# A change to a kernel

A Trainium2 kernel in raw Bass. Each change is traced through the code before it is run; then its result is given, and at the end why.

## The inputs

From the reference program:

~~~python
kernel_name = 'mk_recurrent_d1_jaxref_r8_8d5eb6'
~~~

The reference program's inputs, by name, type and shape:

~~~text
L0_attn_hidden_states: float32 [2, 1024, 512]
L0_attn_W_in: float32 [2048, 512]
L0_attn_conv_w: float32 [1024, 4]
L0_attn_conv_b: float32 [1024]
L0_attn_W_x: float32 [64, 1024]
L0_attn_W_dt: float32 [1024, 32]
L0_attn_b_dt: float32 [1024]
L0_attn_A_log: float32 [1024, 16]
L0_attn_D: float32 [1024]
L0_attn_W_out: float32 [512, 1024]
L0_ffn_gate_w: float32 [512, 8]
L0_ffn_expert_w: float32 [8, 512, 512]
~~~

## The kernel

This version passes the check below. Parts that the changes do not touch are left out, as marked.

~~~python
from contextlib import ExitStack
import concourse.bass as bass
from concourse import mybir
F32 = mybir.dt.float32
I32 = mybir.dt.int32
ALU = mybir.AluOpType
ACT = mybir.ActivationFunctionType
AX_X = mybir.AxisListType.X
P = 128
BATCH, SEQ, H = 2, 1024, 512
D_IN, N, K, R, E = 1024, 16, 4, 32, 8
TOK = BATCH * SEQ
TC = 512
NCH = TOK // TC
PER_ROW = SEQ // TC
NT = D_IN // P
HK = H // P
TT = TC // P
NG = 4
NQ = N // NG
CH = P // NG
NR = P // CH
UNITS = NR * NQ
SSM = R + 2 * N
ONES_ROW = 64
RMS_EPS, LN_EPS = 1e-6, 1e-5
LNEXP, SILU = "natural_log_exp_and_others", "silu_and_others"
# ... lines 28 to 34 stand in the diff
SLOT_STEPS = {2: (0, 1, 2), 3: (3, 4), 4: (5, 6), 5: (7, 8), 6: (9, 10, 11), 7: (12, 13, 14)}
# ... lines 36 to 38 left out
def slots_at(c, t):
    return (SLOT_STEPS if c < NCH - 1 else LAST_SLOT_STEPS).get(t, ())
def early_x(c, t):
    return EARLY_X.get(t) if c < NCH - 1 else None
def late_x(c, t):
    return LATE_X.get(t) if c < NCH - 1 else None
# ... lines 45 to 48 left out
def kept_states(m):
    c, rest = divmod(m, NQ * NT)
# ... lines 51 to 57 stand in the diff
        def ps(name, *shape):
            return ctx.enter_context(nc.psum_tensor(name, [P, *shape], F32))
        def sem(name):
            return ctx.enter_context(nc.semaphore(name))
        xnT = sb("xnT", HK, TOK)
        drive = sb("drive", RING, NR, TC)
        rep = sb("rep", 2, NR, 2, TC)
# ... lines 65 to 71 stand in the diff
        eps = sb("eps", 1)
        xy = sb("xy", 2, NT, TC)
        gate = sb("gate", TC)
        moe = sb("moe", TT, H)
        b_all, c_all = sb("b_all", NQ, TC), sb("c_all", NQ, TC)
# ... lines 77 to 83 stand in the diff
        x_slot = sb("x_slot", H)
        xT_slot = sb("xT_slot", HK, P)
        y_slot = sb("y_slot", H)
        res = sb("res", H)
# ... lines 88 to 90 left out
        ident = sb("ident", P)
        stack = sb("stack", CH)
# ... lines 93 to 107 left out
        consts = spare[3][:, 0:2 * P + SLOTS]
        before, ones, slot_no = consts[:, 0:P], consts[:, P:2 * P], consts[:, 2 * P:2 * P + SLOTS]
        r1, r2, e1, e2, e_no = (spare[3][:, lo:lo + n] for lo, n in ((288, 16), (304, 16), (320, 16), (336, 16), (352, 60)))
# ... lines 111 to 117 stand in the diff
            return sc[:, 2, :] if j < NT and j % 2 else x_ps[:, :]
        def out_bank(c, i):
# ... lines 120 to 132 stand in the diff
        s_c = [sem(f"s_c{q}") for q in range(NQ)]
        s_rep = [sem(f"s_rep{a}") for a in range(2)]
        s_wo = [sem("s_wo0"), sem("s_wo1")]
        s_res = sem("s_res")
        s_out = sem("s_out")
        id_zero, id_ok = sem("id_zero"), sem("id_ok")
        stack_ok = sem("stack_ok")
        a_exp, a_ok = sem("a_exp"), sem("a_ok")
# ... lines 141 to 155 left out
        scaled, comb_ok = sem("scaled"), sem("comb_ok")
# ... lines 157 to 160 left out
        g_mm, g_ok = sem("g_mm"), sem("g_ok")
# ... lines 162 to 169 stand in the diff
        sum_ok = sem("sum_ok")
        gated = sem("gated")
        f_mm, f_ev = sem("f_mm"), sem("f_ev")
        moe_ok = sem("moe_ok")
        o_mm, o_mul, o_add = sem("o_mm"), sem("o_mul"), sem("o_add")
        x_t = x.rearrange("(n p) h -> n p h", p=P)
# ... lines 176 to 185 left out
        def rep_landed(eng, k):
            eng.wait_ge(s_rep[k % 2], REP * (k // 2 + 1))
        @block.sync
        def _(sp):
# ... lines 190 to 193 left out
            for dst, src in ((a_neg[:, :], a_log), (w_ssm[:, :, :], wxp), (w_gate[:, :, :], gate_w),
# ... lines 195 to 197 left out
                sp.dma_start(dst, src).then_inc(s_const, 16)
            for g in range(1, NCH):
                for i in range(TT):
                    sp.dma_start(x_in[:, g * TT + i, :], x_t[g * TT + i]).then_inc(s_x[g], 16)
            def load_w_g(n):
# ... lines 203 to 219 stand in the diff
                sp.dma_start(order[c].rearrange("(p j) o -> p (j o)", p=P),
                             slot_tok[:, SLOTS * c:SLOTS * (c + 1)]).then_inc(s_zero, 16)
            for k in range(16):
                sp.wait_ge(xn_ok, k + 1)
                sp.dma_start(xn_rows[P * k:P * (k + 1), :], x_in[:, k, :]).then_inc(s_xn, 16)
            def load_order(c):
                sp.wait_ge(s_scat, 16 * 2 * TT * (c + 1))
                sp.dma_start(slot_tok[:, SLOTS * c:SLOTS * (c + 1)],
                             order[c].rearrange("(j p) o -> p (j o)", p=P),
                             allow_slow_non_contiguous=True).then_inc(s_list, 16)
            def load_expert(c, j):
                if j >= 2:
                    sp.wait_ge(f_mm, SLOTS * c + j - 1)
                row = sp.value_load(e_row[0:1, SLOTS * c + j:SLOTS * c + j + 1], min_val=0, max_val=P * (E - 1))
                sp.dma_start(w_ring[:, j % 2, :, :], w_rows[bass.ds(row, P), :, :]).then_inc(s_wr[j % 2], 16)
            def load_w_out(c):
                sp.wait_ge(f_mm, SLOTS * (c + 1))
                for slot, half in ((1, 0), (0, 1)):
                    sp.dma_start(w_ring[:, slot, :, :], wring[E + half]).then_inc(s_wr[slot], 16)
            def store_slot(c, j):
# ... lines 240 to 261 stand in the diff
                if c:
                    sp.wait_ge(drive_ok, NQ * (NT * c - 1) + q + 1)
                spread_rows(c, q, 0, b_all, s_b)
            def spread_c(c, q):
                if c:
                    m = NQ * (NT * c - 1) + q
                    sp.wait_ge(low_ok, m + 1)
                    high_done(sp, m)
                spread_rows(c, q, N, c_all, s_c)
            def store(c, i):
                k = TT * c + i
                sp.wait_ge(o_add, k + 1)
                sp.dma_start(out_t[k], moe[:, i, :]).then_inc(s_out, 16)
# ... lines 275 to 287 stand in the diff
            for q in range(NQ):
                spread_c(0, q)
            load_order(0)
            load_expert(0, 0)
            load_expert(0, 1)
# ... lines 293 to 341 stand in the diff
                                     wring[E + half]).then_inc(s_wo[half], 16)
# ... lines 343 to 349 left out
        def _(pool):
# ... lines 351 to 355 left out
            def put_in_order(c, lo, hi):
                for k in range(TT * c + lo, TT * c + hi):
                    for row in (row1, row2):
                        pool.indirect_dma_start(order[c][:, :], bass.IndirectOffsetOnAxis(ap=row[:, k:k + 1], axis=0),
                                                tok_ids[:, k:k + 1], None).then_inc(s_scat, 16)
# ... lines 361 to 367 stand in the diff
                    pool.wait_ge(s_list, 16 * (c + 1))
                pool.indirect_dma_start(x_slot[:, :], None, xn_rows[:, :],
                                        bass.IndirectOffsetOnAxis(ap=slot_tok[:, m:m + 1], axis=0)).then_inc(s_gx, 16)
            def gather_pairs(c, lo, hi):
                if lo == 0:
                    pool.wait_ge(s_ys, 16 * SLOTS * (c + 1))
# ... lines 374 to 380 left out
            def drives(m):
# ... lines 382 to 393 left out
            def high_products(m):
# ... lines 395 to 398 left out
                pool.wait_ge(scan_ok, NR * (m + 1))
# ... lines 400 to 403 left out
                pool.tensor_tensor(drive[:, m % RING, 2:4, :], drive[:, m % RING, 2:4, :],
                                   c_all[:, q:q + 1, :].broadcast_to([P, 2, TC]), ALU.mult).then_inc(pool_ok, 1)
            def add_residual(c, i):
                k = TT * c + i
                pool.wait_ge(o_mul, k + 1)
                pool.wait_ge(s_res, 16 * (k + 1) if c < NCH - 1 else 16 * TT * NCH)
                pool.tensor_tensor(moe[:, i, :], moe[:, i, :], residual(c, i), ALU.add).then_inc(o_add, 1)
            pool.wait_ge(slot_ok, 1)
            pool.wait_ge(s_const, 16 * 9)
            pool.wait_ge(s_zero, 16 * NCH)
# ... lines 414 to 416 left out
            drives(1)
            for n in range(TILES):
# ... lines 419 to 454 stand in the diff
                add_residual(NCH - 1, i)
        @block.scalar
        def _(act):
            links = [0]
            act.preload_act_table_set(LNEXP)
            def link(ins):
                links[0] += 1
                ins.then_inc(act_link, 1)
                act.wait_ge(act_link, links[0])
# ... lines 464 to 468 left out
            def copy_x(j):
# ... lines 470 to 479 left out
                act.activation(x_bank(j), x_pad[:, 0:TC], ACT.Identity, scale=cw[:, t * K:t * K + 1],
                               bias=cb[:, t:t + 1]).then_inc(tap_ok, 1)
# ... lines 482 to 504 left out
            act.copy(logit_T[:, :], f_ps[:, :]).then_inc(lgT_ok, 1)
            for t in range(2, NT):
                copy_x(t)
                silu_x(t)
# ... lines 509 to 533 stand in the diff
                c, t = divmod(n, NT)
# ... lines 535 to 542 left out
            def decays(m, h):
# ... lines 544 to 559 left out
                for r in (2 * h, 2 * h + 1):
                    lo = column(t, q, r)
                    act.activation(sc[:, r, :], rep[:, n % 2, r, 0, :], ACT.Exp,
                                   scale=a_neg[:, lo:lo + 1]).then_inc(decay_ok, 1)
            def copy_slot_T(c, j):
                m = SLOTS * c + j
                act.wait_ge(xt_mm, m + 1)
                if m:
                    act.wait_ge(f_mm, m)
                act.copy(xT_slot[:, :, :], f_ps[:, :].rearrange("p (k t) -> p k t", k=HK)).then_inc(xt_ev, 1)
            def copy_slot_y(c, j):
                m = SLOTS * c + j
                act.wait_ge(f_mm, m + 1)
                if m:
                    act.wait_ge(s_ys, 16 * m)
                act.copy(y_slot[:, :], f_ps[:, :]).then_inc(f_ev, 1)
            def diagonal(n):
                if n:
# ... lines 578 to 587 stand in the diff
                for i in range(TT):
                    act.wait_ge(s_pair[i], 16 * 2 * (c + 1))
                    act.activation(moe[:, i, :], moe[:, i, :], ACT.Copy,
                                   scale=p1[:, TT * c + i:TT * c + i + 1]).then_inc(scaled, 1)
            def silu_moe(c, lo, hi):
                act.wait_ge(comb_ok, TT * c + hi)
                act.activation(moe[:, lo:hi, :], moe[:, lo:hi, :], ACT.Silu).then_inc(moe_ok, hi - lo)
            def rms(c):
                act.wait_ge(ssm_mm, c + 1)
# ... lines 597 to 635 stand in the diff
                silu_gate(n)
# ... lines 637 to 681 stand in the diff
                silu_moe(NCH - 1, i, i + 1)
        @block.vector
        def _(dve):
            links = [0]
            def link(ins):
                links[0] += 1
                ins.then_inc(dve_link, 1)
                dve.wait_ge(dve_link, links[0])
# ... lines 690 to 698 left out
            def variances(chunks):
# ... lines 700 to 710 left out
                dve.tensor_scalar(nv[:, lo:hi], mv[:, lo:hi, 1], LN_EPS, None, ALU.add).then_inc(ln_v, 1)
            def normalise(count, lo, hi):
                dve.wait_ge(ln_r, count)
                newton(nv[:, lo:hi], nr[:, lo:hi], nt_[:, lo:hi])
                for k in range(lo, hi):
                    dve.tensor_scalar(x_in[:, k, :], x_in[:, k, :], mv[:, k, 0:1], nr[:, k:k + 1],
                                      ALU.subtract, ALU.mult).then_inc(xn_ok, 1)
# ... lines 718 to 724 stand in the diff
# ... lines 725 to 814 left out
# ... lines 815 to 833 stand in the diff
                c, t = divmod(n, NT)
# ... lines 835 to 839 left out
                for r in (2 * h, 2 * h + 1):
                    lo = column(t, q, r)
                    to = drive[:, m % RING, r, :] if h and q in POOL_QUADS else sc[:, r, :]
                    dve.wait_ge(decay_ok, NR * m + r + 1)
                    dve.tensor_tensor_scan(to, sc[:, r, :], drive[:, m % RING, r, :],
                                           state[:, lo:lo + 1] if follows else 0.0,
                                           ALU.mult, ALU.add).then_inc(scan_ok, 1)
            def products(m, h):
                n, q = divmod(m, NQ)
                c, t = divmod(n, NT)
                dve.wait_ge(scan_ok, NR * m + 2 * h + 2)
                if t == 0 and h == 0:
                    dve.wait_ge(s_c[q], 16 * (c + 1))
# ... lines 853 to 862 stand in the diff
                c, t = divmod(n, NT)
                dve.wait_ge(sum_ok, NQ * (n + 1))
                dve.wait_ge(g_ok, n + 1)
                dve.tensor_tensor(xy[:, c % 2, t, :], y_ps[:, :], gate[:, :], ALU.mult).then_inc(gated, 1)
            def combine(c):
                for i in range(TT):
                    k = TT * c + i
                    dve.wait_ge(scaled, k + 1)
                    dve.scalar_tensor_tensor(out=moe[:, i, :], in0=second[i], scalar=p2[:, k:k + 1], in1=moe[:, i, :],
                                             op0=ALU.mult, op1=ALU.add).then_inc(comb_ok, 1)
            def out_tile(c, i):
                k = TT * c + i
                dve.wait_ge(o_mm, k + 1)
                dve.wait_ge(moe_ok, k + 1)
# ... lines 877 to 883 stand in the diff
                if c:
                    dve.wait_ge(s_bc0, 16 * c)
                    dve.wait_ge(dt_mm, NT * c)
# ... lines 887 to 930 stand in the diff
                out_tile(NCH - 1, i)
        @block.tensor
        def _(pe):
# ... lines 934 to 966 left out
            def next_x(j):
                c, t = divmod(j, NT)
                pe.wait_ge(s_wx, 16 * (j - NT + 1))
                pe.wait_ge(x_ok, j)
                if t == 0:
                    pe.wait_ge(dtin_ok, c)
                    if c >= 2:
                        pe.wait_ge(o_mul, TT * (c - 1))
                project_x(j, lambda h: w_x[:, h, :])
            def add_ssm(c, t):
                pe.wait_ge(x_ok, NT * c + t + 1)
                mm = pe.matmul(dt_ps[0:SSM, :], w_ssm[:, t, :], xy[:, c % 2, t, :], start=(t == 0), stop=(t == NT - 1))
                if t == NT - 1:
                    mm.then_inc(ssm_mm, 1)
            def means_of(c):
                pe.wait_ge(sq_ok, c + 1)
                pe.wait_ge(x_ok, NT * (c + 1))
                pe.matmul(x_ps[0:SSM, :], mean_w[0:SSM, :], t_e[0:SSM, :], start=True, stop=True).then_inc(mean_mm, 1)
            def step_sizes(k):
                c, t = divmod(k, NT)
                if t == 0:
                    pe.wait_ge(dtin_ok, c + 1)
# ... lines 989 to 1017 stand in the diff
            def expert(c, j):
                m = SLOTS * c + j
# ... lines 1020 to 1032 left out
            def sums(m):
                pe.wait_ge(low_ok, m + 1)
                high_done(pe, m)
                for r in range(NR):
                    last = pe.matmul(y_ps[CH * r:CH * (r + 1), :], stack[:, :], drive[:, m % RING, r, :],
                                     start=False, stop=(m % NQ == NQ - 1))
                last.then_inc(sum_ok, 1)
            def out_tile(c, i, lo=0, hi=NT):
                k = TT * c + i
# ... lines 1042 to 1052 stand in the diff
                    if i == 0:
                        pe.wait_ge(o_mul, TT * c)
# ... lines 1055 to 1064 stand in the diff
                for t in range(lo, hi):
# ... lines 1066 to 1068 left out
                if hi == NT:
                    last.then_inc(o_mm, 1)
# ... lines 1071 to 1095 left out
            for n in range(TILES):
# ... lines 1097 to 1138 stand in the diff
                    out_tile(c - 1, 3)
                if early_x(c, t + 1) is not None:
                    next_x(NT * (c + 1) + early_x(c, t + 1))
                if c == NCH - 1 and t == 4:
                    out_tile(c, 0, 0, 4)
# ... lines 1144 to 1151 stand in the diff
                out_tile(NCH - 1, i, NT - 1, NT)
def kernel(**inputs):
# ... lines 1154 to 1159 left out
    w_dt = np.zeros((NT, P, P), f)
# ... lines 1161 to 1174 left out
    arrays = {
# ... lines 1176 to 1178 left out
        "wdt_in": w_dt,
        "wxp": w_x,
# ... lines 1181 to 1187 stand in the diff
        "token_ids": np.arange(TOK, dtype=np.int32).reshape(TOK // P, P).T,
        "route_consts": consts,
    }
    arrays = {k: np.ascontiguousarray(a) for k, a in arrays.items()}
    nc = bacc.Bacc("TRN2", target_bir_lowering=False, num_devices=1)
# ... lines 1193 to 1202 stand in the diff
~~~

## The check

Each version is built for the chip and then run in the instruction-level simulator with its race detector on. The run must end, and the outputs must be finite and agree with the reference within bounds. A version can fail by a data race, a semaphore race, a deadlock, NaN or inf, wrong values, a read of memory that it has not written, or a refusal by the build. The simulator fills memory that was never written with NaN and refuses most reads of bytes that still belong to an earlier tile.

## Change 1, to the kernel above

~~~diff
--- before.py
+++ after.py
@@ -28,7 +28,7 @@
 TILES = NCH * NT
 QUADS = NQ * TILES
 RING = 4
-REP = 16 * NG * NR
+REP = 16 * NR
 SLOTS = 2 * TC // P + E - 1
 ROWS = SLOTS * P
 POOL_QUADS = (0, 1, 2)
@@ -51,7 +51,7 @@
     kept = 2 * NQ * NT * ((c + 1) // 2)
     return kept + (2 * rest if c % PER_ROW < PER_ROW - 1 else 0)
 def scan_moe(nc, x, wx_in, wg_in, wdt_in, wxp, wring, gate_w, means, a_log, conv_w, conv_b, d_skip,
-             token_ids, route_consts, bc_dram, xn_rows, order, slot_rows, out):
+             token_ids, route_consts, bc_dram, rep_rows, xn_rows, order, slot_rows, out):
     with ExitStack() as ctx:
         def sb(name, *shape, dtype=F32):
             return ctx.enter_context(nc.sbuf_tensor(name, [P, *shape], dtype))
@@ -65,7 +65,7 @@
         w_ring = sb("w_ring", 2, HK, H)
         w_x = sb("w_x", HK, P)
         w_g = sb("w_g", HK, P)
-        w_dt = sb("w_dt", 2, P)
+        w_dt = sb("w_dt", NT, P)
         w_ssm = sb("w_ssm", NT, SSM)
         w_gate = sb("w_gate", HK, CH)
         mean_w = sb("mean_w", SSM)
@@ -77,7 +77,7 @@
         x_pad = sb("x_pad", TC + K - 1)
         halo = sb("halo", NT, K - 1)
         no_halo = sb("no_halo", K - 1)
-        t_e, t_r, t_k = sb("t_e", TC), sb("t_r", TC), sb("t_k", TC)
+        t_e, t_w, t_l = sb("t_e", TC), sb("t_w", TC), sb("t_l", TC)
         dtu = sb("dtu", 2, TC)
         dt, u = dtu[:, 0, :], dtu[:, 1, :]
         dt_in = sb("dt_in", TC)
@@ -111,7 +111,7 @@
         logit_T, past = res, res[:, 0:NCH * SLOTS * E].rearrange("p (c j e) -> p c j e", j=SLOTS, e=E)
         x_in = rep[:, :, :, :, :].rearrange("p a r k t -> p (a r k) t")
         x_w = drive[:, 0:2, :, :].rearrange("p s r t -> p (s r) t")
-        second = [y_slot[:, :], x_slot[:, :], res[:, :], xT_slot[:, :, :].rearrange("p k m -> p (k m)")]
+        second = [x_slot[:, :], xT_slot[:, :, :].rearrange("p k m -> p (k m)"), y_slot[:, :], res[:, :]]
         sc = ps("sc_ps", NR, TC)
         y_ps, x_ps, dt_ps, f_ps = ps("y_ps", TC), ps("x_ps", TC), ps("dt_ps", TC), ps("f_ps", TC)
         def x_bank(j):
@@ -120,13 +120,16 @@
             if c < NCH - 1:
                 return x_ps[:, :] if i % 2 == 0 else f_ps[:, :]
             return (x_ps[:, :], dt_ps[:, :], f_ps[:, :], sc[:, 0, :])[i]
+        def gate_bank(c, t):
+            return x_ps if t == NT - 1 and c < NCH - 1 else dt_ps
         def residual(c, i):
-            return res[:, :] if c < NCH - 1 else b_all[:, i, :]
+            return second[i] if c < NCH - 1 else b_all[:, i, :]
         s_const = sem("s_const")
         s_x = [sem(f"s_x{g}") for g in range(NCH)]
         s_xw = sem("s_xw")
         s_wx, s_wg = sem("s_wx"), sem("s_wg")
-        s_wdt = [sem(f"s_wdt{s}") for s in range(2)]
+        s_wdt = sem("s_wdt")
+        s_dtu = sem("s_dtu")
         s_wr = [sem(f"s_wr{s}") for s in range(2)]
         s_bc0 = sem("s_bc0")
         s_b = [sem(f"s_b{q}") for q in range(NQ)]
@@ -162,8 +165,8 @@
         ssm_mm, sq_ok, mean_mm = sem("ssm_mm"), sem("sq_ok"), sem("mean_mm")
         ssm_r, dtin_ok = sem("ssm_r"), sem("dtin_ok")
         dt_mm = sem("dt_mm")
-        abs_ok, relu_ok, exp_ok, one_ok = sem("abs_ok"), sem("relu_ok"), sem("exp_ok"), sem("one_ok")
-        lost_ok, ln_ok, sp_ok, dt_ok, dt_cp = sem("lost_ok"), sem("ln_ok"), sem("sp_ok"), sem("dt_ok"), sem("dt_cp")
+        abs_ok, exp_ok, ln_ok = sem("abs_ok"), sem("exp_ok"), sem("ln_ok")
+        sp_ok, dt_ok, dt_cp = sem("sp_ok"), sem("dt_ok"), sem("dt_cp")
         decay_ok, drive_ok, scan_ok = sem("decay_ok"), sem("drive_ok"), sem("scan_ok")
         state_ok = sem("state_ok")
         low_ok, high_ok, pool_ok = sem("low_ok"), sem("high_ok"), sem("pool_ok")
@@ -203,17 +206,12 @@
                 if n:
                     sp.wait_ge(g_mm, n)
                 sp.dma_start(w_g[:, :, :], wg_in[n % NT]).then_inc(s_wg, 16)
-            def load_w_dt(k):
-                if k >= 2:
-                    sp.wait_ge(dt_mm, k - 1)
-                sp.dma_start(w_dt[:, k % 2, :], wdt_in[k % NT]).then_inc(s_wdt[k % 2], 16)
             def load_w_x(j):
                 if j > NT:
                     sp.wait_ge(x_mm, j)
                 sp.dma_start(w_x[:, :, :], wx_in[j % NT]).then_inc(s_wx, 16)
             load_w_g(0)
-            load_w_dt(0)
-            load_w_dt(1)
+            sp.dma_start(w_dt[:, :, :], wdt_in.rearrange("t p m -> p t m")).then_inc(s_wdt, 16)
             load_w_x(NT)
             sp.wait_ge(tok_zero, 1)
             for c in range(NCH):
@@ -240,22 +238,27 @@
                 m = SLOTS * c + j
                 sp.wait_ge(f_ev, m + 1)
                 sp.dma_start(slot_rows[c][P * j:P * (j + 1), :], y_slot[:, :]).then_inc(s_ys, 16)
-            def spread(k):
+            def keep_rows(k):
                 sp.wait_ge(dt_ok, k + 1)
                 sp.wait_ge(dt_cp, k + 1)
+                if k >= 2:
+                    rep_landed(sp, k - 2)
+                sp.dma_start(rep_rows[k % 2], dtu[:, :, :].rearrange("p k t -> p (k t)")).then_inc(s_dtu, 16)
+            def spread(k):
+                sp.wait_ge(s_dtu, 16 * (k + 1))
                 if k >= 2:
                     sp.wait_ge(decay_ok, UNITS * (k - 1))
                     sp.wait_ge(drive_ok, NQ * (k - 1))
                 for r in range(NR):
-                    for g in range(NG):
-                        sp.dma_start(rep[CH * g:CH * (g + 1), k % 2, r, :, :],
-                                     dtu[CH * r:CH * (r + 1), :, :]).then_inc(s_rep[k % 2], 16)
+                    rows = rep_rows[k % 2, CH * r:CH * (r + 1), :].rearrange("c (o f) -> c o f", o=1)
+                    sp.dma_start(rep[:, k % 2, r, :, :].rearrange("p k t -> p (k t)"),
+                                 rows.broadcast_to([CH, NG, 2 * TC])).then_inc(s_rep[k % 2], 16)
             def store_rows(c):
                 sp.wait_ge(dtin_ok, c + 1)
                 sp.dma_start(bc_dram[c], dt_in[R:R + 2 * N, :]).then_inc(s_bc0, 16)
             def spread_rows(c, q, k, dst, done):
-                rows = bc_dram[c, k:k + N, :].rearrange("(g q) (o t) -> q g o t", q=NQ, o=1)[q]
-                sp.dma_start(dst[:, q, :], rows.broadcast_to([NG, CH, TC])).then_inc(done[q], 16)
+                rows = bc_dram[c, k:k + N, :].rearrange("(o g q) t -> q o g t", o=1, q=NQ)[q]
+                sp.dma_start(dst[:, q, :], rows.broadcast_to([CH, NG, TC])).then_inc(done[q], 16)
             def spread_b(c, q):
                 if q == 0:
                     sp.wait_ge(s_bc0, 16 * (c + 1))
@@ -275,13 +278,12 @@
             def load_residual(c, i):
                 k = TT * c + i
                 if c < NCH - 1:
-                    sp.wait_ge(comb_ok, TT * (c + 1))
-                    if k:
-                        sp.wait_ge(o_add, k)
+                    sp.wait_ge(comb_ok, k + 1)
                 sp.dma_start(residual(c, i), x_t[k]).then_inc(s_res, 16)
             store_rows(0)
             for q in range(NQ):
                 spread_b(0, q)
+            keep_rows(0)
             sp.wait_ge(s_xn, 16 * 16)
             sp.wait_ge(tr_mm, 16)
             spread(0)
@@ -293,49 +295,60 @@
             for n in range(TILES):
                 c, t = divmod(n, NT)
                 slots = slots_at(c, t)
-                if t < NT - 1:
-                    spread(n + 1)
-                if n < TILES - 1:
-                    load_w_g(n + 1)
-                if n + 2 < TILES:
-                    load_w_dt(n + 2)
-                if c and t == 0:
-                    store_slot(c - 1, SLOTS - 1)
-                    load_w_out(c - 1)
-                    load_order(c)
-                    for q in range(NQ):
-                        spread_c(c, q)
-                if c and t == 1:
-                    load_residual(c - 1, 0)
-                    load_residual(c - 1, 1)
-                    load_residual(c - 1, 2)
-                if c and t == 2:
-                    load_residual(c - 1, 3)
-                    for i in range(TT):
-                        store(c - 1, i)
-                    sp.wait_ge(o_mm, TT * c)
-                    load_expert(c, 0)
-                    load_expert(c, 1)
+                chunk_end = t == NT - 1 and c < NCH - 1
                 if t and slots_at(c, t - 1):
                     j = slots_at(c, t - 1)[-1]
                     store_slot(c, j)
                     if j + 2 < SLOTS:
                         load_expert(c, j + 2)
-                if early_x(c, t) is not None and early_x(c, t) < NT - 1:
-                    load_w_x(NT * (c + 1) + early_x(c, t) + 1)
-                if t == NT - 1 and c < NCH - 1:
+                if c and t == 0:
+                    store_slot(c - 1, SLOTS - 1)
+                if chunk_end:
                     store_rows(c + 1)
                     for q in range(NQ):
                         spread_b(c + 1, q)
+                    spread_c(c + 1, 0)
+                if c and t == 0:
+                    spread_c(c, 2)
+                    spread_c(c, 3)
+                    load_w_out(c - 1)
+                    load_order(c)
+                if n + 1 < TILES and not chunk_end:
+                    keep_rows(n + 1)
+                if early_x(c, t) is not None and early_x(c, t) < NT - 1:
+                    load_w_x(NT * (c + 1) + early_x(c, t) + 1)
+                if n + 1 < TILES:
+                    load_w_g(n + 1)
+                if n + 1 < TILES and not chunk_end:
                     spread(n + 1)
-                for j in slots[:-1]:
-                    store_slot(c, j)
-                    if j + 2 < SLOTS:
-                        load_expert(c, j + 2)
+                if c and t == 1:
+                    for i in range(TT):
+                        load_residual(c - 1, i)
+                if c and t == 2:
+                    store(c - 1, 0)
+                    store(c - 1, 1)
+                    sp.wait_ge(o_mm, TT * c)
+                    load_expert(c, 0)
+                    load_expert(c, 1)
+                if slots:
+                    store_slot(c, slots[0])
+                    if slots[0] + 2 < SLOTS:
+                        load_expert(c, slots[0] + 2)
+                if chunk_end:
+                    keep_rows(n + 1)
+                    spread_c(c + 1, 1)
+                    spread(n + 1)
                 if late_x(c, t) is not None:
                     load_w_x(NT * (c + 1) + late_x(c, t) + 1)
                 if early_x(c, t) == NT - 1 and c + 2 < NCH:
                     load_w_x(NT * (c + 2))
+                for j in slots[1:-1]:
+                    store_slot(c, j)
+                    if j + 2 < SLOTS:
+                        load_expert(c, j + 2)
+                if c and t == 2:
+                    store(c - 1, 2)
+                    store(c - 1, 3)
                 if c == NCH - 1 and t == 3:
                     for half in range(2):
                         sp.dma_start(xy[:, 1 - c % 2, HK * half:HK * (half + 1), :],
@@ -361,7 +374,7 @@
             def gather_slot(c, j):
                 m = SLOTS * c + j
                 if c and j == 0:
-                    pool.wait_ge(comb_ok, TT * c)
+                    pool.wait_ge(o_add, TT * (c - 1) + 1)
                 if m:
                     pool.wait_ge(xt_mm, m)
                 if j == 0:
@@ -419,36 +432,33 @@
                 c, t = divmod(n, NT)
                 slots = slots_at(c, t)
                 drives(NQ * n + 2)
-                if slots:
-                    gather_slot(c, slots[0])
                 if c and t == 0:
                     gather_pairs(c - 1, 0, 2)
                 if c < NCH - 1 and t == 1:
                     put_in_order(c + 1, 0, 2)
-                if c and t == 2:
-                    add_residual(c - 1, 2)
                 high_products(NQ * n)
                 drives(NQ * n + 3)
                 if c and t == 0:
                     gather_pairs(c - 1, 2, TT)
                 if c < NCH - 1 and t == 1:
                     put_in_order(c + 1, 2, TT)
-                if c and t == 2:
-                    add_residual(c - 1, 3)
+                if len(slots) > 1:
+                    gather_slot(c, slots[1])
                 high_products(NQ * n + 1)
                 drives(NQ * n + 4)
-                if len(slots) > 1:
-                    gather_slot(c, slots[1])
-                if c and t == 1:
-                    add_residual(c - 1, 0)
-                high_products(NQ * n + 2)
-                drives(NQ * n + 5)
                 if len(slots) > 2:
                     gather_slot(c, slots[2])
                 if c and t == 1:
+                    add_residual(c - 1, 0)
+                if c and t == 2:
+                    add_residual(c - 1, 3)
+                high_products(NQ * n + 2)
+                drives(NQ * n + 5)
+                if c and t == 1:
                     add_residual(c - 1, 1)
-                if c == NCH - 1 and t == NT - 1:
-                    pass
+                    add_residual(c - 1, 2)
+                if t < NT - 1 and slots_at(c, t + 1):
+                    gather_slot(c, slots_at(c, t + 1)[0])
                 if c == NCH - 1 and t == NT - 2:
                     gather_pairs(c, 0, TT)
             for i in range(TT):
@@ -509,25 +519,20 @@
             act.preload_act_table_set(LNEXP)
             act.wait_ge(lg_d, 1)
             act.activation(logit[:, :, :], logit[:, :, :], ACT.Exp).then_inc(lg_e, 1)
-            def magnitude(k):
+            def softplus(k):
                 act.wait_ge(dt_mm, k + 1)
                 if k:
                     act.wait_ge(dt_ok, k)
                 act.activation(t_e[:, :], dt_ps[:, :], ACT.Abs).then_inc(abs_ok, 1)
-                act.activation(t_r[:, :], dt_ps[:, :], ACT.Relu).then_inc(relu_ok, 1)
-            def one_plus(k):
                 act.wait_ge(abs_ok, k + 1)
                 act.activation(t_e[:, :], t_e[:, :], ACT.Exp, scale=-1.0).then_inc(exp_ok, 1)
                 act.wait_ge(exp_ok, k + 1)
-                act.wait_ge(relu_ok, k + 1)
-                act.activation(dt_ps[:, :], t_e[:, :], ACT.Identity, bias=1.0).then_inc(one_ok, 1)
-            def logarithm(k):
-                act.wait_ge(lost_ok, k + 1)
-                act.activation(dt_ps[:, :], t_e[:, :], ACT.Ln, bias=1.0).then_inc(ln_ok, 1)
+                act.activation(t_w[:, :], t_e[:, :], ACT.Identity, bias=1.0)
+                act.activation(t_l[:, :], t_e[:, :], ACT.Ln, bias=1.0).then_inc(ln_ok, 1)
             def keep_dt(k):
                 act.wait_ge(dt_ok, k + 1)
                 if k:
-                    rep_landed(act, k - 1)
+                    act.wait_ge(s_dtu, 16 * k)
                 act.copy(dt, dt_ps[:, :]).then_inc(dt_cp, 1)
             def keep_states(m, h):
                 n, q = divmod(m, NQ)
@@ -578,10 +583,11 @@
                     act.wait_ge(skip_mm, n)
                 act.activation(diag[:, :], ident[:, :], ACT.Copy, scale=dsk[:, n % NT:n % NT + 1]).then_inc(diag_ok, 1)
             def silu_gate(n):
+                c, t = divmod(n, NT)
                 act.wait_ge(g_mm, n + 1)
                 if n:
                     act.wait_ge(gated, n)
-                act.activation(gate[:, :], f_ps[:, :], ACT.Silu).then_inc(g_ok, 1)
+                act.activation(gate[:, :], gate_bank(c, t)[:, :], ACT.Silu).then_inc(g_ok, 1)
             def scale_first(c):
                 if c == 0:
                     act.wait_ge(prob_ok, 1)
@@ -597,39 +603,43 @@
                 if c:
                     act.wait_ge(dt_ok, NT * c)
                 act.activation(t_e[0:SSM, :], dt_ps[0:SSM, :], ACT.Square).then_inc(sq_ok, 1)
+            def rms_root(c):
                 act.wait_ge(mean_mm, c + 1)
-                link(act.activation(t_r[0:SSM, :], x_ps[0:SSM, :], ACT.Ln, bias=eps[0:SSM, 0:1]))
-                act.activation(t_r[0:SSM, :], t_r[0:SSM, :], ACT.Exp, scale=-0.5).then_inc(ssm_r, 1)
+                link(act.activation(t_w[0:SSM, :], x_ps[0:SSM, :], ACT.Ln, bias=eps[0:SSM, 0:1]))
+                act.activation(t_w[0:SSM, :], t_w[0:SSM, :], ACT.Exp, scale=-0.5).then_inc(ssm_r, 1)
             rms(0)
-            magnitude(0)
-            one_plus(0)
-            logarithm(0)
+            rms_root(0)
+            softplus(0)
             keep_dt(0)
-            magnitude(1)
-            one_plus(1)
+            softplus(1)
             act.wait_ge(a_ok, 1)
             decays(0, 0)
-            decays(0, 1)
-            logarithm(1)
             for n in range(TILES):
                 c, t = divmod(n, NT)
                 m = NQ * n
                 slots = slots_at(c, t)
                 early, late = early_x(c, t), late_x(c, t)
                 chunk_end = t == NT - 1 and c < NCH - 1
-                chain = n + 2 < TILES and t < NT - 1 and not (t == NT - 2 and c < NCH - 1)
+                rms_tile = t == NT - 2 and c < NCH - 1
+                decays(m, 1)
+                if chunk_end:
+                    softplus(n + 1)
+                elif t < NT - 1:
+                    keep_dt(n + 1)
+                if t and len(slots_at(c, t - 1)) > 1:
+                    copy_slot_y(c, slots_at(c, t - 1)[-1])
+                elif c and t == 0:
+                    copy_slot_y(c - 1, SLOTS - 1)
                 diagonal(n)
-                if t < NT - 1:
-                    keep_dt(n + 1)
-                if chunk_end:
-                    magnitude(n + 1)
-                    one_plus(n + 1)
+                decays(m + 1, 0)
                 if early is not None:
                     copy_x(NT * (c + 1) + early)
-                decays(m + 1, 0)
                 decays(m + 1, 1)
                 if chunk_end:
-                    logarithm(n + 1)
+                    keep_dt(n + 1)
+                if slots:
+                    copy_slot_T(c, slots[0])
+                decays(m + 2, 0)
                 act.preload_act_table_set(SILU)
                 if early is not None:
                     silu_x(NT * (c + 1) + early)
@@ -637,45 +647,34 @@
                 if c and t == 1:
                     silu_moe(c - 1, 0, TT)
                 act.preload_act_table_set(LNEXP)
-                if chain:
-                    magnitude(n + 2)
-                decays(m + 2, 0)
+                decays(m + 2, 1)
                 if slots:
-                    copy_slot_T(c, slots[0])
-                decays(m + 2, 1)
-                if chunk_end:
-                    keep_dt(n + 1)
-                if chain:
-                    one_plus(n + 2)
+                    copy_slot_y(c, slots[0])
                 if late is not None:
                     copy_x(NT * (c + 1) + late)
-                if chunk_end:
-                    magnitude(n + 2)
-                    one_plus(n + 2)
+                if len(slots) > 2:
+                    copy_slot_T(c, slots[1])
                 decays(m + 3, 0)
-                if slots:
-                    copy_slot_y(c, slots[0])
+                if len(slots) == 2:
+                    copy_slot_T(c, slots[1])
+                if rms_tile:
+                    rms(c + 1)
+                if c and t == 0:
+                    scale_first(c - 1)
                 decays(m + 3, 1)
-                if chain or chunk_end:
-                    logarithm(n + 2)
-                if len(slots) > 1:
-                    copy_slot_T(c, slots[1])
+                if len(slots) > 2:
+                    copy_slot_y(c, slots[1])
+                if rms_tile:
+                    rms_root(c + 1)
+                elif n + 2 < TILES:
+                    softplus(n + 2)
+                decays(m + 4, 0)
                 if late is not None:
                     act.preload_act_table_set(SILU)
                     silu_x(NT * (c + 1) + late)
                     act.preload_act_table_set(LNEXP)
-                if c and t == 0:
-                    scale_first(c - 1)
-                if len(slots) > 1:
-                    copy_slot_y(c, slots[1])
-                if t == NT - 2 and c < NCH - 1:
-                    rms(c + 1)
-                decays(m + 4, 0)
                 if len(slots) > 2:
                     copy_slot_T(c, slots[2])
-                decays(m + 4, 1)
-                if len(slots) > 2:
-                    copy_slot_y(c, slots[2])
             scale_first(NCH - 1)
             act.preload_act_table_set(SILU)
             for i in range(TT):
@@ -718,7 +717,7 @@
             variances([0])
             normalise(1, 0, TT)
             dve.wait_ge(id_ok, 1)
-            link(dve.tensor_reduce(stack[:, :], ident[:, :].rearrange("p (g c) -> p c g", g=NG), AX_X, ALU.add))
+            link(dve.tensor_reduce(stack[:, :], ident[:, :].rearrange("p (c g) -> p c g", g=NG), AX_X, ALU.add))
             dve.sem_inc(stack_ok, 1)
             dve.wait_ge(a_exp, 1)
             dve.tensor_scalar(a_neg[:, :], a_neg[:, :], -1.0, None, ALU.mult).then_inc(a_ok, 1)
@@ -815,19 +814,18 @@
             for j in range(4, NT):
                 convolve(j)
             route_rows()
-            def lost_bits(k):
-                dve.wait_ge(one_ok, k + 1)
-                dve.scalar_tensor_tensor(out=t_k[:, :], in0=dt_ps[:, :], scalar=-1.0, in1=t_e[:, :],
-                                         op0=ALU.add, op1=ALU.subtract).then_inc(lost_ok, 1)
             def step_sizes(k):
                 c, t = divmod(k, NT)
                 dve.wait_ge(ln_ok, k + 1)
-                link(dve.tensor_tensor(dt_ps[:, :], dt_ps[:, :], t_r[:, :], ALU.add))
-                dve.tensor_tensor(dt_ps[:, :], dt_ps[:, :], t_k[:, :], ALU.subtract).then_inc(sp_ok, 1)
+                link(dve.scalar_tensor_tensor(out=dt_ps[:, :], in0=dt_ps[:, :], scalar=0.0, in1=t_e[:, :],
+                                              op0=ALU.max, op1=ALU.add))
+                link(dve.scalar_tensor_tensor(out=dt_ps[:, :], in0=t_w[:, :], scalar=-1.0, in1=dt_ps[:, :],
+                                              op0=ALU.add, op1=ALU.subtract))
+                dve.tensor_tensor(dt_ps[:, :], t_l[:, :], dt_ps[:, :], ALU.subtract).then_inc(sp_ok, 1)
                 dve.wait_ge(sp_ok, k + 1)
                 dve.wait_ge(x_ok, k + 1)
                 if k:
-                    rep_landed(dve, k - 1)
+                    dve.wait_ge(s_dtu, 16 * k)
                 dve.tensor_tensor(u, dt_ps[:, :], xy[:, c % 2, t, :], ALU.mult).then_inc(dt_ok, 1)
             def scans(m, h):
                 n, q = divmod(m, NQ)
@@ -853,10 +851,7 @@
                 dve.tensor_tensor(drive[:, m % RING, 2 * h:2 * h + 2, :], sc[:, 2 * h:2 * h + 2, :],
                                   c_all[:, q:q + 1, :].broadcast_to([P, 2, TC]),
                                   ALU.mult).then_inc(high_ok if h else low_ok, 1)
-            def quad(m):
-                scans(m, 0)
-                products(m, 0)
-                scans(m, 1)
+            def high(m):
                 if m % NQ not in POOL_QUADS:
                     products(m, 1)
             def gate_tile(n):
@@ -877,7 +872,7 @@
                 dve.tensor_tensor(moe[:, i, :], out_bank(c, i), moe[:, i, :], ALU.mult).then_inc(o_mul, 1)
             def rms(c):
                 dve.wait_ge(ssm_r, c + 1)
-                r, mean, tmp = t_r[0:SSM, :], x_ps[0:SSM, :], t_k[0:SSM, :]
+                r, mean, tmp = t_w[0:SSM, :], x_ps[0:SSM, :], t_l[0:SSM, :]
                 link(dve.scalar_tensor_tensor(out=mean, in0=mean, scalar=RMS_EPS, in1=r, op0=ALU.add, op1=ALU.mult))
                 link(dve.tensor_tensor(mean, mean, r, ALU.mult))
                 link(dve.scalar_tensor_tensor(out=tmp, in0=mean, scalar=-3.0, in1=r, op0=ALU.add, op1=ALU.mult))
@@ -887,44 +882,54 @@
                 dve.scalar_tensor_tensor(out=dt_in[0:SSM, :], in0=tmp, scalar=-0.5, in1=dt_ps[0:SSM, :],
                                          op0=ALU.mult, op1=ALU.mult).then_inc(dtin_ok, 1)
             rms(0)
-            lost_bits(0)
             step_sizes(0)
-            lost_bits(1)
             route_weights()
             for n in range(TILES):
                 c, t = divmod(n, NT)
                 m = NQ * n
                 early, late = early_x(c, t), late_x(c, t)
                 chunk_end = t == NT - 1 and c < NCH - 1
-                chain = n + 2 < TILES and t < NT - 1 and not (t == NT - 2 and c < NCH - 1)
-                if t < NT - 1:
-                    step_sizes(n + 1)
-                quad(m)
+                rms_tile = t == NT - 2 and c < NCH - 1
+                scans(m, 0)
+                products(m, 0)
+                if n == 0:
+                    step_sizes(1)
+                scans(m, 1)
+                high(m)
                 if n:
                     gate_tile(n - 1)
                 if chunk_end:
-                    lost_bits(n + 1)
+                    step_sizes(n + 1)
+                scans(m + 1, 0)
+                products(m + 1, 0)
                 if early is not None:
                     convolve(NT * (c + 1) + early)
-                quad(m + 1)
-                if chunk_end:
-                    step_sizes(n + 1)
-                quad(m + 2)
-                if chain or chunk_end:
-                    lost_bits(n + 2)
+                if c and t == 2:
+                    out_tile(c - 1, 3)
+                scans(m + 1, 1)
+                high(m + 1)
+                scans(m + 2, 0)
+                products(m + 2, 0)
+                if c and t == 1:
+                    out_tile(c - 1, 0)
+                scans(m + 2, 1)
+                high(m + 2)
                 if late is not None:
                     convolve(NT * (c + 1) + late)
                 if c and t == 1:
-                    out_tile(c - 1, 0)
                     out_tile(c - 1, 1)
-                quad(m + 3)
+                scans(m + 3, 0)
+                products(m + 3, 0)
                 if c and t == 0:
                     combine(c - 1)
+                scans(m + 3, 1)
+                high(m + 3)
                 if c and t == 1:
                     out_tile(c - 1, 2)
-                    out_tile(c - 1, 3)
-                if t == NT - 2 and c < NCH - 1:
+                if rms_tile:
                     rms(c + 1)
+                elif n + 2 < TILES:
+                    step_sizes(n + 2)
             gate_tile(TILES - 1)
             combine(NCH - 1)
             for i in range(TT):
@@ -989,29 +994,31 @@
                 if k:
                     pe.wait_ge(dt_ok, k)
                     pe.wait_ge(dt_cp, k)
-                pe.wait_ge(s_wdt[k % 2], 16 * (k // 2 + 1))
-                pe.matmul(dt_ps[:, :], w_dt[:, k % 2, :], dt_in[:, :], start=True, stop=True).then_inc(dt_mm, 1)
+                if k >= 2:
+                    pe.wait_ge(g_ok, k - 1)
+                pe.wait_ge(s_wdt, 16)
+                pe.matmul(dt_ps[:, :], w_dt[:, t, :], dt_in[:, :], start=True, stop=True).then_inc(dt_mm, 1)
             def gate_in(n):
                 c, t = divmod(n, NT)
                 pe.wait_ge(s_wg, 16 * (n + 1))
                 if n:
                     pe.wait_ge(g_ok, n)
-                if t and slots_at(c, t - 1):
-                    pe.wait_ge(f_ev, SLOTS * c + slots_at(c, t - 1)[-1] + 1)
-                elif t == 0 and 0 < c:
-                    pe.wait_ge(f_ev, SLOTS * c)
-                elif c and t == 2:
-                    pe.wait_ge(o_mul, TT * c)
+                if gate_bank(c, t) is x_ps:
+                    pe.wait_ge(dtin_ok, c + 2)
+                else:
+                    pe.wait_ge(dt_ok, min(n + 2, TILES))
+                    pe.wait_ge(dt_cp, min(n + 2, TILES))
                 for h in range(HK):
-                    mm = pe.matmul(f_ps[:, :], w_g[:, h, :], xnT[:, h, TC * c:TC * (c + 1)],
+                    mm = pe.matmul(gate_bank(c, t)[:, :], w_g[:, h, :], xnT[:, h, TC * c:TC * (c + 1)],
                                    start=(h == 0), stop=(h == HK - 1))
                 mm.then_inc(g_mm, 1)
-            def turn_slot(n, c, j):
+            def turn_slot(c, j):
                 m = SLOTS * c + j
                 pe.wait_ge(s_gx, 16 * (m + 1))
-                pe.wait_ge(g_ok, n + 1)
                 if m:
                     pe.wait_ge(f_ev, m)
+                if c and j == 0:
+                    pe.wait_ge(o_mul, TT * c)
                 for h in range(HK):
                     last = pe.transpose(f_ps[:, P * h:P * (h + 1)], x_slot[:, P * h:P * (h + 1)], ident[:, :])
                 last.then_inc(xt_mm, 1)
@@ -1042,11 +1049,11 @@
                 pe.wait_ge(gated, NT * c + hi)
                 if c < NCH - 1:
                     if i == 0:
-                        pe.wait_ge(dtin_ok, c + 2)
+                        pe.wait_ge(g_ok, NT * (c + 1))
                         pe.wait_ge(s_wr[1], 16 * 8 * (c + 1))
                         pe.wait_ge(s_wr[0], 16 * 9 * (c + 1))
                     elif i == 1:
-                        pe.wait_ge(g_ok, NT * (c + 1) + 2)
+                        pe.wait_ge(f_ev, SLOTS * (c + 1))
                     else:
                         pe.wait_ge(o_mul, k - 1)
                 elif lo == 0:
@@ -1055,10 +1062,8 @@
                         pe.wait_ge(s_wo[0], 16)
                         pe.wait_ge(s_wo[1], 16)
                     elif i == 1:
-                        pe.wait_ge(dt_cp, TILES)
-                        pe.wait_ge(dt_ok, TILES)
+                        pe.wait_ge(g_ok, TILES)
                     elif i == 2:
-                        pe.wait_ge(g_ok, TILES)
                         pe.wait_ge(f_ev, SLOTS * NCH)
                     else:
                         pe.wait_ge(low_ok, QUADS)
@@ -1097,42 +1102,44 @@
                 c, t = divmod(n, NT)
                 m = NQ * n
                 slots = slots_at(c, t)
-                early, late = early_x(c, t), late_x(c, t)
+                late = late_x(c, t)
+                chunk_end = t == NT - 1 and c < NCH - 1
+                rms_tile = t == NT - 2 and c < NCH - 1
+                if chunk_end:
+                    step_sizes(n + 1)
                 if n:
                     sums(m - 1)
+                if slots and t > 2:
+                    turn_slot(c, slots[0])
                 gate_in(n)
-                if n + 2 < TILES and t < NT - 2 or c == NCH - 1 and t == NT - 2 and n + 2 < TILES:
-                    step_sizes(n + 2)
-                if t == NT - 1 and c < NCH - 1:
-                    step_sizes(n + 1)
                 skip(n)
                 sums(m)
-                if slots:
-                    turn_slot(n, c, slots[0])
-                if late is not None:
-                    next_x(NT * (c + 1) + late)
+                if slots and t == 2:
+                    turn_slot(c, slots[0])
                 if c and t == 0:
                     out_tile(c - 1, 0)
                 if slots:
                     expert(c, slots[0])
-                if t == NT - 2 and c < NCH - 1:
-                    pe.wait_ge(dt_cp, n + 2)
-                    pe.wait_ge(dt_ok, n + 2)
+                if late is not None:
+                    next_x(NT * (c + 1) + late)
+                sums(m + 1)
+                if rms_tile:
+                    pe.wait_ge(g_ok, n + 1)
                     for s in range(NT):
                         add_ssm(c + 1, s)
-                if t == NT - 1 and c < NCH - 1:
+                elif n + 2 < TILES:
                     step_sizes(n + 2)
-                if c and t == 1:
+                if len(slots) > 1:
+                    turn_slot(c, slots[1])
+                if c and t == 0:
                     out_tile(c - 1, 1)
-                sums(m + 1)
                 if len(slots) > 1:
-                    turn_slot(n, c, slots[1])
                     expert(c, slots[1])
-                if t == NT - 2 and c < NCH - 1:
+                sums(m + 2)
+                if rms_tile:
                     means_of(c + 1)
-                sums(m + 2)
                 if len(slots) > 2:
-                    turn_slot(n, c, slots[2])
+                    turn_slot(c, slots[2])
                     expert(c, slots[2])
                 if c and t == 1:
                     out_tile(c - 1, 2)
@@ -1144,8 +1151,8 @@
                 if c == NCH - 1 and t >= 5:
                     out_tile(c, 0, t - 1, t)
                 if c == NCH - 1 and t == NT - 1:
+                    out_tile(c, 2, 0, NT - 1)
                     out_tile(c, 1, 0, NT - 1)
-                    out_tile(c, 2, 0, NT - 1)
             sums(QUADS - 1)
             out_tile(NCH - 1, 3, 0, NT - 1)
             for i in range(TT):
@@ -1181,7 +1188,7 @@
         "wring": np.concatenate([experts, w_out]),
         "gate_w": gate_w.reshape(HK, P, CH).transpose(1, 0, 2),
         "means": mean_w,
-        "a_log": v["A_log"].reshape(NT, NR, CH, NG, NQ).transpose(3, 2, 0, 4, 1).reshape(P, NT * UNITS),
+        "a_log": v["A_log"].reshape(NT, NR, CH, NG, NQ).transpose(2, 3, 0, 4, 1).reshape(P, NT * UNITS),
         "conv_w": v["conv_w"].reshape(NT, P, K).transpose(1, 0, 2).reshape(P, NT * K),
         "conv_b": v["conv_b"].reshape(NT, P).T,
         "d_skip": v["D"].reshape(NT, P).T,
@@ -1193,10 +1200,11 @@
     aps = [nc.dram_tensor(k, a.shape, I32 if a.dtype == np.int32 else F32, kind="ExternalInput").ap()
            for k, a in arrays.items()]
     bc = nc.dram_tensor("bc_rows", (NCH, 2 * N, TC), F32, kind="Internal").ap()
+    rep_rows = nc.dram_tensor("rep_rows", (2, P, 2 * TC), F32, kind="Internal").ap()
     xn_rows = nc.dram_tensor("xn_rows", (TOK, H), F32, kind="Internal").ap()
     order = [nc.dram_tensor(f"order{c}", (ROWS, 1), I32, kind="Internal").ap() for c in range(NCH)]
     slot_rows = [nc.dram_tensor(f"slot_rows{c}", (ROWS, H), F32, kind="Internal").ap() for c in range(NCH)]
     out = nc.dram_tensor("out", (TOK, H), F32, kind="ExternalOutput").ap()
-    scan_moe(nc, *aps, bc, xn_rows, order, slot_rows, out)
+    scan_moe(nc, *aps, bc, rep_rows, xn_rows, order, slot_rows, out)
     r = run_bass_kernel_spmd(nc, [arrays], core_ids=[0])
     return r.results[0]["out"].reshape(BATCH, SEQ, H)
~~~

### Trace

1. Diff, in order.
   - `REP` drops from 16·NG·NR to 16·NR; `rep_rows` (DRAM) is new.
   - `w_dt` holds all NT tiles; `t_r`/`t_k` become `t_w`/`t_l`.
   - `second` is reordered, `gate_bank` added, `residual` returns `second[i]`.
   - `s_wdt` becomes a single semaphore; `s_dtu` is new; `relu_ok`, `one_ok`, `lost_ok` go.
   - SP: `keep_rows`, new `spread` and `spread_rows`, `load_residual` waits, loop order.
   - Pool: `gather_slot` wait and loop order.
   - ACT: `softplus`, `keep_dt`, `silu_gate` bank, `rms_root`, loop order.
   - DVE: `stack`, `step_sizes`, loop order.
   - PE: `step_sizes`, `gate_in`, `turn_slot`, `out_tile` waits, loop order.
   - Host: `a_log` transpose and the new DRAM tensor.

2. Layout: does every operand move to the same partition map? The new `rep` DMA broadcasts rows CH·r..CH·r+31 as [32, 4, 1024], so partition 4c+g gets row CH·r+c. `spread_rows` uses `"(o g q) t -> q o g t"` and broadcasts to [CH, NG, TC]: partition 4c+g gets state g·NQ+q. `a_log` with `transpose(2, 3, 0, 4, 1)` puts (CH, NG) in front, and `stack` sums `"p (c g) -> p c g"`, so stack[p, c] is 1 where p//4 = c. All four agree. Each `spread` issues four DMAs, 4·16 = 64 = REP.

3. Softplus algebra. `t_e` = e = exp(-|x|), `t_w` = 1+e, `t_l` = ln(1+e). DVE forms max(x,0)+e, then (t_w−1) minus that, then t_l minus that: ln(1+e) − ((1+e−1)−e) + max(x,0), the earlier correction. Each instruction has at most one PSUM tensor input, and `link` orders the in-place steps. `t_w` has no increment of its own, but the following Ln on ACT raises `ln_ok`. The Trainium skill calls ScalarE's queue strict FIFO and has updates fire on completion; the detector's treatment of this pair is less explicit, but the order is sound there.

4. `dt_ps` now carries step sizes and gates. At n = 0, `gate_in(0)` waits `dt_ok` and `dt_cp` of 2, so step 1 has been consumed; `step_sizes(2)` then waits `g_ok` 1. At n = 6, `gate_in(6)` waits 8, and `add_ssm` follows `pe.wait_ge(g_ok, n + 1)`. At n = 7 `step_sizes(8)` is first and needs `dtin_ok` 2; the gate goes to `x_ps` after `dtin_ok` 2. At n = 31 the minimum caps the waits at 32, and `out_tile(3, 1)` waits `g_ok` 32. No overlap.

5. `x_ps` and `f_ps`. `out_tile(c, 0)` waits `g_ok` NT·(c+1), so the chunk-end gate has been read. `out_tile(c, 1)` waits `f_ev` SLOTS·(c+1). `turn_slot(c, 0)` waits `o_mul` TT·c, covering both odd output tiles. Closed by those lines.

6. Can the new order deadlock at a chunk end? At n = 7 SP needs `f_ev` for slot 12 before `keep_rows(8)` and `spread(8)`. ACT reaches `copy_slot_y(12)` after `decays(30, 1)`, which needs scans of quad 29; DVE reaches those after `step_sizes(8)`, which needs `s_dtu` 128, i.e. `keep_rows(7)`, already issued. Pool reaches `drives(32)` only after `high_products(29)`, enough for `spread_c(1, 1)`. At t = 2, `out_tile(c-1, 3)` on DVE comes after an optional early convolution; the `EARLY_X` and `LATE_X` tables are left out, so that place cannot be settled, and no cycle is shown.

7. New DMA semaphores. `s_wdt` receives one load and is awaited at 16. For `s_dtu`, can `keep_rows(k+1)` be in flight beside k? It waits `dt_ok` k+2, and DVE's step k+1 waits `s_dtu` 16·(k+1). One transfer at a time. DRAM row reuse is covered by `rep_landed(sp, k - 2)`.

8. `second` as gather destination and residual buffer. `gather_pairs` waits all stores of the chunk in `s_ys`, which implies the last `turn_slot`, `expert` and `store_slot` are finished with `x_slot`, `xT_slot` and `y_slot`. `load_residual(c, i)` waits `comb_ok` k+1, so the combine has read `second[i]`. `gather_slot(c, 0)` waits `o_add` TT·(c−1)+1, tile 0's residual having been added. The bytes are ordered on the overwrite side.

9. Does the read side know its own residual has landed? The old lines were `sp.wait_ge(comb_ok, TT * (c + 1))` and `if k: sp.wait_ge(o_add, k)`, because all tiles shared `res`; that second wait also kept one DMA on `s_res` at a time. It is removed. At n = 9 SP runs `for i in range(TT): load_residual(c - 1, i)`. By the end of n = 8 DVE's `combine(0)` raises `comb_ok` to 4, so the waits 1, 2, 3, 4 can all pass at once. Four DMAs then go out back to back, each `.then_inc(s_res, 16)`.

10. The consumer is unchanged: `pool.wait_ge(s_res, 16 * (k + 1) if c < NCH - 1 else 16 * TT * NCH)`. For k = 0 the wait is 16. DMA 0 may have contributed 12 when DMAs 1, 2 and 3 contribute 4 more; `s_res` reaches 16 with part of `x_slot` still holding gathered expert rows. The Trainium skill, on why a DMA increments by 16, states exactly this for two DMAs in flight sharing a semaphore, and that completion is not FIFO per issuing engine.

11. Could something else serialise them? `add_residual(0, 0)` waits `o_mul` 1, which depends on matmuls and `moe_ok`, not on residual loads. Nothing on SP between the four iterations waits for `s_res` or `o_add`. The waits 32 and 48 are ambiguous alike; only 64 is a full total. The last chunk also issues several, but its wait is the whole 256, which is unambiguous. So the waits for chunks 0 to 2 can be met by different increments, on every schedule's ordering graph.

12. Weighing. The layout, PSUM sharing and softplus close. The unsignalled `t_w` write and the hidden `EARLY_X` table leave small doubts. The removed `o_add` wait leaves four loads in flight on `s_res` with intermediate thresholds, first met at n = 9. The forecast is a refusal by the semaphore check on `s_res`.

Verdict before the run: it fails with a semaphore race (chance of passing: 9 in 100).

### Result

The version failed with a semaphore race.

~~~text
SemaphoreRace: Pool (I-2106) waits for semaphore $125 s_res >= 16, which can be met by SP (I-566) (incremented it to 16) and also by SP (I-572) (incremented it to 64): on hardware the wait may pass after either.
~~~

## Trying a fix

Steps 9 and 10 found it: Pool (I-2106) is the tile-0 wait for 16 on `s_res`, while SP (I-566) and SP (I-572) are residual loads reaching 16 and 64. One repair is one semaphore per residual tile, which keeps the change's overlapping loads.

~~~diff
--- before.py
+++ after.py
@@ -137,5 +137,5 @@
         s_rep = [sem(f"s_rep{a}") for a in range(2)]
         s_wo = [sem("s_wo0"), sem("s_wo1")]
-        s_res = sem("s_res")
+        s_res = [sem(f"s_res{i}") for i in range(TT)]
         s_out = sem("s_out")
         id_zero, id_ok = sem("id_zero"), sem("id_ok")
@@ -280,5 +280,5 @@
                 if c < NCH - 1:
                     sp.wait_ge(comb_ok, k + 1)
-                sp.dma_start(residual(c, i), x_t[k]).then_inc(s_res, 16)
+                sp.dma_start(residual(c, i), x_t[k]).then_inc(s_res[i], 16)
             store_rows(0)
             for q in range(NQ):
@@ -420,5 +420,5 @@
                 k = TT * c + i
                 pool.wait_ge(o_mul, k + 1)
-                pool.wait_ge(s_res, 16 * (k + 1) if c < NCH - 1 else 16 * TT * NCH)
+                pool.wait_ge(s_res[i], 16 * (c + 1))
                 pool.tensor_tensor(moe[:, i, :], moe[:, i, :], residual(c, i), ALU.add).then_inc(o_add, 1)
             pool.wait_ge(slot_ok, 1)
~~~

Each `s_res[i]` gets one load per chunk, so 16·(c+1) is a full total. The next chunk's load of tile i follows `comb_ok`, hence pair gathers that Pool issues after `add_residual` of the previous chunk. The last chunk's loads are in left-out lines and likely call `load_residual` late enough. Three semaphores are added where the change removed more. A direct use of `s_res` in a left-out line, or a second fault in the new order, is the remaining risk. Chance of passing: 77 in 100.

The patched version passed the check.

The pass confirms that no printed or left-out line needed the single `s_res`, and no second fault showed. The patch cures the fault: the four loads still overlap, and nothing of the change is given up. In the last chunk each tile now waits for its own load instead of all 256. The try's sentence on semaphores needs a net count: change 1 took out five and added two, so it removed three net, not more, and the patched version has as many as the first one. That those loads go through `load_residual` late enough was a guess at left-out lines, which the pass supports. The patched version was not run on a chip.

## Why change 1 failed

Before the change, `if k: sp.wait_ge(o_add, k)` protected the Pool wait: load k was issued only after tile k − 1 had consumed its own. The deciding rule is in the message and in the Trainium skill's DMA page: DMAs in flight that share a semaphore can meet a threshold before the awaited one has landed. By that page a chip could add stale bytes of `x_slot`; that was not run.

The trace in hindsight. The forecast was right. Steps 9 and 10 decided it, and they hold.

Step 6's "which needs scans of quad 29" rests on the left-out head of `decays`, and step 11's "The last chunk also issues several" on calls that are not printed. Step 6 also left the convolution tables open. Step 11's last sentence is too wide: in chunks 0 to 2 the waits of tiles 0, 1 and 2 are ambiguous, but tile 3's wait, for 64, 128 or 192, is a full total.

The patched version differs from the failing one only in `s_res`, so in the simulator its pass settles the unsignalled `t_w` write, the bank sharing and the deadlock doubts. On a chip these remain not run.

To carry over. When a change drops a wait that spaced out DMAs on one semaphore, count how many can now be in flight and test each consumer's threshold below the full total. Giving each tile its own buffer does not separate completions that still share a semaphore.
